# A change to a kernel

A Trainium2 kernel in raw Bass. Each change is traced through the code before it is run; then its result is given, and at the end why.

## The inputs

From the reference program:

~~~python
kernel_name = 'mk_hybrid_d1_jaxref_r8_f4bfc9'
~~~

The reference program's inputs, by name, type and shape:

~~~text
L0_attn_a_hidden_states: float32 [4, 512, 512]
L0_attn_a_Wqkv: float32 [1536, 512]
L0_attn_a_q_ln_w: float32 [512]
L0_attn_a_q_ln_b: float32 [512]
L0_attn_a_k_ln_w: float32 [512]
L0_attn_a_k_ln_b: float32 [512]
L0_attn_a_Wout: float32 [512, 512]
L0_attn_b_Wq: float32 [512, 512]
L0_attn_b_bq: float32 [512]
L0_attn_b_Wk: float32 [512, 512]
L0_attn_b_bk: float32 [512]
L0_attn_b_Wv: float32 [512, 512]
L0_attn_b_bv: float32 [512]
L0_attn_b_Wo: float32 [512, 512]
L0_attn_b_bo: float32 [512]
L0_ffn_gate_q: int32 [1376, 512]
L0_ffn_gate_scale: float32 [1376]
L0_ffn_gate_A: float32 [512, 32]
L0_ffn_gate_B: float32 [32, 1376]
L0_ffn_up_q: int32 [1376, 512]
L0_ffn_up_scale: float32 [1376]
L0_ffn_up_A: float32 [512, 32]
L0_ffn_up_B: float32 [32, 1376]
L0_ffn_down_q: int32 [512, 1376]
L0_ffn_down_scale: float32 [512]
L0_ffn_down_A: float32 [1376, 32]
L0_ffn_down_B: float32 [32, 512]
~~~

## The kernel

This version passes the check below. Parts that the changes do not touch are left out, as marked.

~~~python
from contextlib import ExitStack
import concourse.bass as bass
from concourse import mybir
F32 = mybir.dt.float32
F32R = mybir.dt.float32r
F16 = mybir.dt.float16
BF16 = mybir.dt.bfloat16
I32 = mybir.dt.int32
ALU = mybir.AluOpType
ACT = mybir.ActivationFunctionType
AX = mybir.AxisListType
RMAX = bass.bass_isa.ReduceOp.max
P = 128
B, S, D = 4, 512, 512
H, HD = 32, 16
I_FFN, RANK = 1376, 32
NT = S // P
NK = D // P
NC = -(-I_FFN // P)
IP = NC * P
CLIP = 8.0
EPS = 1e-5
LR_SCALE, Q_ZERO, Q_STEP = 0.02, 7.5, 0.005
X_SCALE = 2048.0
W_TOP = 30000.0
MASKED = -1e32
HPB = 4
UPH = NT
VW = 3 * HD + 1
BIG = 3e38
def program(nc, a, out):
    ctx = ExitStack()
    with ctx:
        def sb(name, shape, dt):
            return ctx.enter_context(nc.sbuf_tensor(name, shape, dt))
        sem_count = [0]
        phase_sems = []
        def sem_all(name):
            return ctx.enter_context(nc.semaphore(name))
        def sem(name):
            sem_count[0] += 1
            phase_sems.append(nc.alloc_semaphore(name=f"{name}_{sem_count[0]}"))
            return phase_sems[-1]
        def end_phase():
# ... lines 45 to 49 left out
            with nc.Block() as block:
                @block.sync
                def _(sp):
                    for first, end in runs:
                        sp.sem_clear(range(first, end))
# ... lines 55 to 57 left out
        bank = [ctx.enter_context(nc.psum_tensor(f"bank{i}", [P, 512], F32)) for i in range(8)]
        x = sb("x", [P, B * NT * D], F32)
        ident = sb("ident", [P, P], F32)
        gu_hi = sb("gu_hi", [P, NK, 2, IP], F16)
        gu_lo = sb("gu_lo", [P, NK, 2, IP], F16)
        down_dram = nc.dram_tensor("down_weights", (P, NC, D), F32).ap()
# ... lines 64 to 70 stand in the diff
            sem_count[0] += 1
            return local, [local.enter_context(nc.sbuf_tensor(f"{n}_{sem_count[0]}", s, d)) for n, s, d in specs]
        waits_over = sem_all("waits_over")
        def hold(engine, semaphore, value):
            engine.wait_ge(semaphore, value)
            engine.sem_inc(waits_over, 1)
        def rows(w):
            return w.rearrange("(k p) n -> p k n", p=P)
# ... lines 79 to 100 stand in the diff
            allmax = sem("all_reduced")
# ... lines 102 to 279 stand in the diff
                def _(act):
                    act.wait_ge(stat, 5)
                    for k in range(NK):
                        act.activation(qkv_hi[:, k, :], w_raw[:, k, :], ACT.Copy, scale=wsc).then_inc(hi, 1)
                @block.vector
                def _(dve):
                    dve.wait_ge(loaded, 16 * len(weights))
                    for k in range(NK):
# ... lines 288 to 307 stand in the diff
            end_phase()
        class Norm:
            def __init__(self, xn, x_hi, x_lo, stats):
                self.xn, self.x_hi, self.x_lo = xn, x_hi, x_lo
                self.raw = stats[:, 0:24].rearrange("p (i s) -> p i s", s=6)
# ... lines 313 to 323 left out
            def take_stats(self, dve, b, i):
                dve.bn_stats(self.raw[:, i, :], x[:, bass.ds((b * NT + i) * D, D)]).then_inc(self.stats, 1)
            def aggregate(self, dve, b):
                hold(dve, self.stats, b * NT + NT)
                for i in range(NT):
                    dve.bn_aggr(self.mv[:, i, :], self.raw[:, i, :]).then_inc(self.aggr, 1)
                dve.wait_ge(self.aggr, b * NT + NT)
                dve.tensor_scalar(self.var, self.mv[:, :, 1], EPS, None, ALU.add).then_inc(self.eps, 1)
            def scale(self, dve, b, i):
                if i == 0:
                    dve.wait_ge(self.inv, b + 1)
                dve.tensor_scalar(self.xn[:, i, :], x[:, bass.ds((b * NT + i) * D, D)], self.mv[:, i, 0:1],
                                  self.rstd[:, i:i + 1], ALU.subtract, ALU.mult).then_inc(self.xn_ready, 1)
# ... lines 337 to 342 left out
            def invert(self, pool, b):
                pool.wait_ge(self.eps, b + 1)
                pool.tensor_tensor(self.rstd, self.var, minus_half[:, 0:NT], ALU.pow).then_inc(self.inv, 1)
            def low(self, dve, b, k, src):
                dve.wait_ge(self.hi_done, b * NK + k + 1)
                dve.scalar_tensor_tensor(out=self.x_lo[:, k, :], in0=src[:], scalar=X_SCALE,
                                         in1=self.x_hi[:, k, :], op0=ALU.mult, op1=ALU.subtract)\
                    .then_inc(self.lo_done, 1)
            def high(self, act, b, k, src):
                act.wait_ge(self.turned, b * NK + k + 1)
                act.activation(self.x_hi[:, k, :], src[:], ACT.Copy, scale=X_SCALE).then_inc(self.hi_done, 1)
            def turn(self, pe, b, k, dst):
                pe.wait_ge(self.xn_ready, b * NT + NT)
# ... lines 356 to 362 stand in the diff
            UPP = 2 * UPH
            TRI = NT * (NT + 1) // 2 * P
            local, (qkv, v_parts, split_q, split_k, q_t, k_t, s_buf, p_hi, p_lo, head_bias, x_hi, x_lo,
                    xn, attn, stats) = arena(
                ("qk", [P, 2, NT, D], F32), ("v_parts", [P, NT, H, VW], BF16),
                ("split_q", [P, NT, P], F32R), ("split_k", [P, NT, P], F32R),
                ("q_t", [P, 2, S], F32R), ("k_t", [P, 2, S], F32R),
                ("s_buf", [P, TRI], F32), ("p_hi", [P, TRI], F16), ("p_lo", [P, TRI], F16),
                ("head_bias", [P, HPB, S], F32), ("x_hi", [P, NK, S], F16), ("x_lo", [P, NK, S], F16),
                ("xn", [P, NT, D], F32), ("attn", [P, NT, D], F32),
# ... lines 373 to 376 left out
            rsum = stats[:, 44:52]
            q_raw = stats[:, 52:100].rearrange("p (i s) -> p i s", s=6)
# ... lines 379 to 384 stand in the diff
            q_stats = sem("qk_bn_stats")
            q_aggr = sem("qk_bn_aggr")
# ... lines 387 to 428 left out
            PV_BANKS = (bank[5], bank[6])
# ... lines 430 to 449 left out
            UNIT_BANKS = (bank[0], bank[1], bank[7], bank[2], bank[3], bank[4])
            O_TURN_BANK, OUT_BANK = bank[5], bank[6]
# ... lines 452 to 457 stand in the diff
                        i, g = UNITS[u]
                        if u == 0:
# ... lines 460 to 463 left out
                        for k in range(NK):
                            for xs, ws in ((x_hi, qkv_hi), (x_lo, qkv_hi), (x_hi, qkv_lo)):
# ... lines 466 to 488 left out
                    def turn_probs(b, hg, n):
                        pe.wait_ge(p_ready, (b * GROUPS + hg) * UPB + n + 1)
                        wait(pe, lo_ready, block_of(b, hg, n) - 2)
                        src, dst = s_buf[:, block_span(n)], turned_probs(n)
# ... lines 493 to 561 left out
                        group(b, GROUPS - 1, last=True, prefetch=prefetch)
                    for k in range(NK):
# ... lines 564 to 569 stand in the diff
                            project(b + 1, u)
                        turn_out(b, 0)
# ... lines 572 to 579 left out
                def _(act):
                    def evacuate(b, u, dst):
                        act.wait_ge(proj, b * 12 + u + 1)
                        act.activation(dst, unit_bank(u)[:], ACT.Copy, scale=c_qkv).then_inc(evac, 1)
                    def values_of(b, i, between=None):
# ... lines 585 to 590 left out
                        act.copy(vv[:, :, 0:HD], tmp[:, 0, :].rearrange("p (h d) -> p h d", d=HD)).then_inc(v_h, 1)
# ... lines 592 to 594 left out
                    def copy_pair(b, hg, pp, g):
                        pair = (b * GROUPS + hg) * PAIRS + pp
                        wait(act, qk_turned, 2 * pair + g + 1)
                        act.copy((q_t, k_t)[g][:, pp % 2, :], TURN_BANK[:]).then_inc(qk_t_ready, 1)
                    def exps(b, hg, n):
                        unit = (b * GROUPS + hg) * UPB + n
                        wait(act, s_masked, unit + 1)
                        act.activation(s_buf[:, span(n)], s_buf[:, span(n)], ACT.Exp,
                                       bias=neg_max[:, n % 4:n % 4 + 1], scale=-1.0).then_inc(p_ready, 1)
                    def highs(b, hg, n):
                        wait(act, p_turned, block_of(b, hg, n) + 1)
                        wait(act, pv_done, block_of(b, hg, n) - 2)
                        act.copy(p_hi[:, block_span(n)], turned_probs(n)).then_inc(hi_ready, 1)
# ... lines 608 to 653 left out
                def _(dve):
# ... lines 655 to 662 left out
                    def finish_qk(b):
                        for u in range(QK_UNITS):
                            i, g = UNITS[u]
                            dst = qkv[:, g, i, :]
# ... lines 667 to 716 left out
                    def mask_max(b, hg, n):
# ... lines 718 to 725 left out
                        dve.tensor_tensor_reduce(out=s_buf[:, span(n)], in0=bank[n % 2][:, 0:w], in1=table,
                                                 scale=-1.0, scalar=BIG, op0=ALU.add, op1=ALU.min,
# ... lines 728 to 732 left out
                    def pair_sum(b, hg, pp):
                        wait(dve, pv_done, ((b * GROUPS + hg) * PAIRS + pp + 1) * 6)
                        src = PV_BANKS[pp % 2][:, 0:2 * NT * VW].rearrange("p (i v) -> p i v", v=VW)
                        dve.reciprocal(rsum, src[:, :, 3 * HD]).then_inc(r_ready, 1)
                        parts = src[:, :, 0:3 * HD].rearrange("p (h i) (t c) -> p h i c t", h=2, t=3)
                        for h in range(2):
                            dve.tensor_reduce(attn[:, :, bass.ds((hg * HPB + 2 * pp + h) * HD, HD)],
                                              parts[:, h], AX.X, ALU.add).then_inc(pv_sum, 1)
                    def pair_out(b, hg, pp):
# ... lines 742 to 746 left out
                        rs = rsum.rearrange("p (h i) -> p i h", h=2).unsqueeze(3).to_broadcast([P, NT, 2, HD])
                        dve.tensor_tensor(cols, cols, rs, ALU.mult).then_inc(o_ready, 1)
# ... lines 749 to 773 left out
                    def add_out(b, i):
# ... lines 775 to 777 left out
                        xt = x[:, bass.ds((b * NT + i) * D, D)]
                        dve.tensor_tensor(xt, OUT_BANK[:], xt, ALU.add).then_inc(x_added, 1)
# ... lines 780 to 782 left out
                            group(b, hg)
                        group(b, GROUPS - 1, last=True, prefetch=prefetch)
# ... lines 785 to 790 stand in the diff
                    with dve.Fori(0, B - 1) as b:
                        heads(b, True)
# ... lines 793 to 796 left out
                    heads(B - 1, False)
                    for i in range(NT):
# ... lines 799 to 804 stand in the diff
                    pool.wait_ge(ones, 1)
                    def gain(b, i):
                        pool.wait_ge(q_norm, b * 8 + 2 * i + 2)
                        for g in range(2):
                            pool.tensor_tensor(qkv[:, g, i, :], qkv[:, g, i, :], lnw[:, g, :], ALU.mult)\
# ... lines 810 to 814 left out
                    def split(b, hg, pp, g):
                        pair = (b * GROUPS + hg) * PAIRS + pp
                        wait(pool, qk_turned, 2 * pair + g - 1)
                        src = qkv[:, g, :, bass.ds((hg * HPB + 2 * pp) * HD, 2 * HD)]\
# ... lines 819 to 834 left out
                    def finish_qk(b):
                        norm.invert(pool, b)
                        if is_b:
                            hold(pool, norm.xn_ready, b * NT + NT)
                            for i in range(NT):
                                xt = x[:, bass.ds((b * NT + i) * D, D)]
                                pool.tensor_tensor(xt, xt, bias_out[:], ALU.add).then_inc(bo_added, 1)
                            hold(pool, evac, b * 12 + QK_UNITS)
                        else:
                            for i in range(NT):
                                hold(pool, q_eps, b * NT + i + 1)
                                pool.tensor_tensor(q_rstd[:, 2 * i:2 * i + 2], q_var[:, 2 * i:2 * i + 2],
                                                   minus_half[:, 0:2], ALU.pow).then_inc(q_inv, 1)
# ... lines 848 to 850 left out
                            hold(pool, q_done_v, b * 2 + 2)
                    def heads(b):
                        with pool.Fori(0, GROUPS) as hg:
                            for pp in range(PAIRS):
                                for g in range(2):
                                    split(b, hg, pp, g)
                                    if not is_b:
# ... lines 858 to 863 stand in the diff
                        finish_qk(b + 1)
                    heads(B - 1)
            local.close()
            end_phase()
        def ffn(last_layer):
            local, (xn, x_hi, x_lo, dn_hi, dn_lo, sig, hid, h_hi, h_lo, stats, w_down) = arena(
                ("xn", [P, NT, D], F32), ("fx_hi", [P, NK, S], F16), ("fx_lo", [P, NK, S], F16),
# ... lines 871 to 875 left out
            down_in = [sem("down_loaded") for _ in range(3)]
# ... lines 877 to 892 left out
            with nc.Block() as block:
                @block.tensor
                def _(pe):
# ... lines 896 to 904 left out
                    def contract(b, c, s, first=False, end=False):
                        pe.wait_ge(hlo, b * NC + c + 1)
# ... lines 907 to 944 left out
                def _(act):
                    def chunk(b, c, s, free=True):
                        act.wait_ge(gate_ready, b * NC + c + 1)
                        act.activation(sig[:, s, :], bank[4 + 2 * s][:], ACT.Silu, scale=c_gu[:]).then_inc(sig_ready, 1)
                        act.wait_ge(hid_ready, b * NC + c + 1)
                        if free:
                            act.wait_ge(down, b * NC + c - 1)
                        act.copy(h_hi[:, s, :], hid[:, s, :]).then_inc(hhi, 1)
                    def batch(b, begin, more):
                        if begin:
                            for k in range(NK):
                                norm.high(act, b, k, turn_banks[k])
                            for third, loaded in zip(thirds, down_in):
                                act.wait_ge(loaded, 16)
                                for c in third:
                                    act.copy(dn_hi[:, c, :], w_down[:, c, :]).then_inc(dhi, 1)
                        chunk(b, 0, 0, free=not begin)
                        chunk(b, 1, 1, free=not begin)
                        with act.Fori(0, PAIRS) as j:
                            for s in range(2):
                                chunk(b, 2 * j + 2 + s, s)
                        chunk(b, NC - 1, 0)
                        if more:
                            for k in range(NK):
                                norm.high(act, b + 1, k, turn_banks[k])
                    batch(0, True, True)
                    with act.Fori(1, B - 1) as b:
                        batch(b, False, True)
                    batch(B - 1, False, False)
                @block.vector
                def _(dve):
                    def chunk(b, c, s):
                        dve.wait_ge(sig_ready, b * NC + c + 1)
                        dve.wait_ge(up_ready, b * NC + c + 1)
                        dve.scalar_tensor_tensor(out=hid[:, s, :], in0=bank[5 + 2 * s][:], scalar=c_gu[:],
                                                 in1=sig[:, s, :], op0=ALU.mult, op1=ALU.mult)\
                            .then_inc(hid_ready, 1)
                        dve.wait_ge(hhi, b * NC + c + 1)
                        dve.tensor_tensor(h_lo[:, s, :], hid[:, s, :], h_hi[:, s, :].bitcast(F32), ALU.subtract)\
                            .then_inc(hlo, 1)
                    def batch(b, begin, more):
                        if begin:
                            norm.normalise(dve, b)
                            for k in range(NK):
                                norm.low(dve, b, k, turn_banks[k])
                            for c in range(NC):
                                dve.wait_ge(dhi, c + 1)
                                dve.tensor_tensor(dn_lo[:, c, :], w_down[:, c, :], dn_hi[:, c, :].bitcast(F32),
                                                  ALU.subtract).then_inc(dlo, 1)
                        chunk(b, 0, 0)
                        chunk(b, 1, 1)
                        if more:
                            norm.normalise(dve, b + 1)
                        with dve.Fori(0, PAIRS) as j:
                            for s in range(2):
                                chunk(b, 2 * j + 2 + s, s)
                        chunk(b, NC - 1, 0)
                        if more:
                            for k in range(NK):
                                norm.low(dve, b + 1, k, turn_banks[k])
                        dve.wait_ge(down, b * NC + NC)
                        for i in range(NT):
                            xt = x[:, bass.ds((b * NT + i) * D, D)]
                            dve.tensor_tensor(xt, bank[i][:], xt, ALU.add).then_inc(x_added, 1)
                    batch(0, True, True)
                    with dve.Fori(1, B - 1) as b:
                        batch(b, False, True)
                    batch(B - 1, False, False)
                @block.gpsimd
                def _(pool):
                    with pool.Fori(0, B) as b:
                        norm.invert(pool, b)
                @block.sync
                def _(sp):
                    for third, loaded in zip(thirds, down_in):
                        cs = slice(third[0], third[-1] + 1)
                        sp.dma_start(w_down[:, cs, :], down_dram[:, cs, :]).then_inc(loaded, 16)
                    if last_layer:
                        with sp.Fori(0, B) as b:
                            sp.wait_ge(x_added, b * NT + NT)
                            sp.dma_start(out_v[:, bass.ds(b * NT, NT), :], x_v[:, bass.ds(b * NT, NT), :])\
                                .then_inc(stored, 16)
# ... lines 1027 to 1055 stand in the diff
    import numpy as np
    import concourse.bacc as bacc
    from concourse.bass_utils import run_bass_kernel_spmd
# ... lines 1059 to 1093 left out
~~~

## The check

Each version is built for the chip and then run in the instruction-level simulator with its race detector on. The run must end, and the outputs must be finite and agree with the reference within bounds. A version can fail by a data race, a semaphore race, a deadlock, NaN or inf, wrong values, a read of memory that it has not written, or a refusal by the build. The simulator fills memory that was never written with NaN and refuses most reads of bytes that still belong to an earlier tile. The race detector takes semaphore waits and drains, with what follows from them, as order. Queue order serves between TensorE's matmuls and transposes, except in the row-tile case below; on another engine it does not order a compute instruction's write after an earlier compute instruction's read, whatever the distance. It also counts as data races, when nothing orders them, two engines on one PSUM bank and 32-partition quadrant, reads included; two matmuls from different row tiles of one tiling mode into one bank and quadrant; and two Pool instructions in which different Q7 cores both read or both write the same 16 partitions, the cores being counted from each operand's start partition. A wait on an engine's compute instruction covers its earlier compute instructions. Most reads of SBUF or PSUM bytes last written under another tensor's name are refused, padding included.

## Change 1, to the kernel above

~~~diff
--- before.py
+++ after.py
@@ -64,7 +64,7 @@
         minus_half = sb("minus_half", [P, 2 * NT], F32)
         c_gu = sb("c_gu", [P, 1], F32)
         small = sb("small", [P, 64], F32)
-        gmax, rmax, wsc, c_qkv, c_q = (small[:, i:i + 1] for i in range(5))
+        gmax, rmax, wsc, c_qkv, c_q, w_gu_scale = (small[:, i:i + 1] for i in range(6))
         chunk_max = small[:, 8:32]
         def arena(*specs):
             local = ExitStack()
@@ -79,22 +79,35 @@
         def bcast(v):
             return v.rearrange("(a n) -> a n", a=1).partition_broadcast(P)
         def prepare():
-            local, (w_down, q_raw, w_gu, scale_b, a_t, b_lr, q_down, scale_d, ad_t, bd_lr) = arena(
-                ("w_down", [P, NC, D], F32),
-                ("q_raw", [P, 2, I_FFN], I32), ("w_gu", [P, NK, 2, I_FFN], F32), ("scale_b", [P, 2, I_FFN], F32),
-                ("a_t", [RANK, 2, D], F32), ("b_lr", [RANK, 2, 512], F32),
-                ("q_down", [P, 2, D], I32), ("scale_d", [P, D], F32),
-                ("ad_t", [RANK, 2, P], F32), ("bd_lr", [RANK, D], F32))
-            loaded = sem("x_loaded")
-            small_in = sem("lowrank_loaded")
-            q_in = [sem("q_loaded_even"), sem("q_loaded_odd")]
-            qd_in = [sem("qd_loaded_even"), sem("qd_loaded_odd")]
-            blr_in = sem("b_lr_loaded")
-            ad_in = [sem("ad_loaded_even"), sem("ad_loaded_odd")]
+            local, (q_raw, w_gu, scale_b, scale_d, a_parts, b_parts, ad_parts, bd_parts) = arena(
+                ("q_raw", [P, 3, I_FFN], I32), ("w_gu", [P, NK, 2, I_FFN], F32), ("scale_b", [P, 2, I_FFN], F32),
+                ("scale_d", [P, D], F32), ("a_parts", [3 * RANK, 2, D], F32R),
+                ("b_parts", [3 * RANK, 2, I_FFN], F32R), ("ad_parts", [3 * RANK, I_FFN], F32R),
+                ("bd_parts", [3 * RANK, D], F32R))
+            def part(buffer, o, shape):
+                n = shape[0] * shape[1]
+                v = buffer[0:3 * RANK, o:o + n]
+                return v.rearrange("r (g c) -> r g c", g=shape[0])
+            gu_flat = w_gu[:].rearrange("p k g n -> p (k g n)")
+            a_raw = part(gu_flat, 4 * I_FFN, (2, D))
+            b_raw = part(gu_flat, 4 * I_FFN + 2 * D, (2, I_FFN))
+            x_room = x[:, NT * D:]
+            w_raw = x_room[:, 0:NK * 3 * D].rearrange("p (k n) -> p k n", k=NK)
+            down_ring = wo
+            ad_raw = part(gu_flat, 4 * I_FFN + 2 * D + 2 * I_FFN, (1, I_FFN))
+            bd_raw = down_ring[0:3 * RANK, 2, :]
+            x_in = sem("x_loaded")
+            scales_in = sem("scales_loaded")
+            q_in = [sem(f"q_loaded_{i}") for i in range(3)]
+            lr_in = [sem(f"lowrank_loaded_{i}") for i in range(3)]
+            lr_hi = sem("lowrank_hi")
+            lr_lo = sem("lowrank_parts")
+            qkv_in = sem("qkv_loaded")
             made = sem("identity_zeroed")
             ident_made = sem("identity_made")
             scaled = sem("scales_ready")
             deq = sem("dequantised")
+            deq_down = sem("down_dequantised")
             ab = sem("lowrank_product")
             summed = sem("weights_summed")
             maxed = sem("chunk_max_ready")
@@ -102,178 +115,213 @@
             stat = sem("weight_scale_steps")
             hi = sem("weight_hi")
             lo = sem("weight_lo")
+            lo_pool = sem("weight_lo_pool")
             padded = sem("pads_zeroed")
-            down_stored = sem("down_stored")
+            down_stored = [sem(f"down_stored_{i}") for i in range(3)]
+            qkv_maxed = sem("qkv_max")
+            qkv_allmax = sem("qkv_all_reduced")
+            qkv_stat = sem("qkv_scale_steps")
+            qkv_h = sem("qkv_hi_done")
+            qkv_l = sem("qkv_lo_done")
             NQ = 2 * NK
             pieces = [(0, 512), (512, 512), (1024, I_FFN - 1024)]
-            ab_units = [(g, p, k) for g in range(2) for p in range(3) for k in range(NK)]
+            ab_units = [(g, k, p) for g in range(2) for k in range(NK) for p in range(3)]
+            base = len(ab_units)
+            def down_rows(n):
+                return min(P, I_FFN - n * P)
+            def ring(c):
+                return c % 3 if c < NC - 1 else 3
             with nc.Block() as block:
                 @block.sync
                 def _(sp):
-                    sp.dma_start(scale_b[:, 0, :], bcast(a["gate_scale"])).then_inc(small_in, 16)
-                    sp.dma_start(scale_b[:, 1, :], bcast(a["up_scale"])).then_inc(small_in, 16)
-                    sp.dma_start(scale_d[:], bcast(a["down_scale"])).then_inc(small_in, 16)
-                    sp.dma_start(a_t[:, 0, :], a["gate_A_t"]).then_inc(small_in, 16)
-                    sp.dma_start(a_t[:, 1, :], a["up_A_t"]).then_inc(small_in, 16)
-                    sp.dma_start(bd_lr[:], a["down_B"]).then_inc(small_in, 16)
                     for n in range(NQ):
-                        src = rows(a["gate_q_t" if n < NK else "up_q_t"])
-                        if n >= 2:
-                            sp.wait_ge(deq, n - 1)
-                        sp.dma_start(q_raw[:, n % 2, :], src[:, n % NK, :]).then_inc(q_in[n % 2], 16)
-                    for n in range(NC):
-                        r = min(P, I_FFN - n * P)
-                        if n >= 2:
-                            sp.wait_ge(deq, NQ + n - 1)
-                        sp.dma_start(q_down[0:r, n % 2, :], a["down_q_t"][n * P:n * P + r, :])\
-                            .then_inc(qd_in[n % 2], 16)
-                    sp.dma_start(x[:].rearrange("p (t d) -> p t d", d=D),
-                                 a["x"].rearrange("(t p) d -> p t d", p=P)).then_inc(loaded, 16)
-                    sp.wait_ge(loaded, 16)
-                    sp.wait_ge(padded, 3)
-                    for n in range(NC):
-                        sp.wait_ge(summed, len(ab_units) + n + 1)
-                        sp.dma_start(down_dram[:, n, :], w_down[:, n, :]).then_inc(down_stored, 16)
-                    sp.wait_ge(down_stored, 16 * NC)
+                        if n >= 3:
+                            sp.wait_ge(deq, n - 2)
+                        sp.dma_start(q_raw[:, n % 3, :], rows(a["gate_q_t" if n < NK else "up_q_t"])[:, n % NK, :])\
+                            .then_inc(q_in[n % 3], 16)
+                    sp.dma_start(w_raw, rows(a["Wqkv_t"])).then_inc(qkv_in, 16)
+                    for c in range(NC):
+                        n, r = NQ + c, down_rows(c)
+                        if c < 3:
+                            sp.wait_ge(deq, n - 2)
+                        else:
+                            sp.wait_ge(deq_down, c - 2)
+                        sp.dma_start(q_raw[0:r, n % 3, 0:D], a["down_q_t"][c * P:c * P + r, :])\
+                            .then_inc(q_in[n % 3], 16)
+                    sp.dma_start(x[:, 0:NT * D].rearrange("p (t d) -> p t d", d=D),
+                                 a["x"].rearrange("(t p) d -> p t d", p=P)[:, 0:NT, :]).then_inc(x_in, 16)
+                    for c in range(NC):
+                        sp.wait_ge(summed, base + c + 1)
+                        sp.dma_start(down_dram[:, c, :], down_ring[:, ring(c), :]).then_inc(down_stored[c % 3], 16)
+                    sp.wait_ge(x_in, 16)
+                    for i in range(3):
+                        sp.wait_ge(down_stored[i], 16 * len(range(i, NC, 3)))
                 @block.gpsimd
                 def _(pool):
-                    pool.memset(minus_half[:], -0.5)
+                    pool.memset(minus_half[:], -0.5).then_inc(made, 1)
+                    pool.wait_ge(made, 1)
                     pool.memset(ident[:], 0.0).then_inc(made, 1)
-                    pool.wait_ge(made, 1)
+                    pool.wait_ge(made, 2)
                     pool.affine_select(out=ident[:], in_=ident[:], compare_op=ALU.not_equal, fill=1.0, base=0,
                                        pattern=[[-1, P]], channel_multiplier=1).then_inc(ident_made, 1)
+                    pool.wait_ge(ident_made, 1)
+                    second, third = slice(RANK, 2 * RANK), slice(2 * RANK, 3 * RANK)
+                    factors = []
+                    for g in range(2):
+                        factors += [(a_parts[second, g, :], a_raw[second, g, :]),
+                                    (b_parts[third, g, :], b_raw[third, g, :])]
+                    factors += [(ad_parts[second, :], ad_raw[second, 0, :]), (bd_parts[third, :], bd_raw[third, :])]
+                    for m, (parts, raw) in enumerate(factors):
+                        if m >= 1:
+                            pool.wait_ge(lr_lo, m)
+                        pool.wait_ge(lr_hi, m + 1)
+                        pool.tensor_tensor(parts, raw, parts.bitcast(F32), ALU.subtract).then_inc(lr_lo, 1)
+                    pool.wait_ge(lr_lo, 6)
                     pool.memset(gu_hi[:, :, :, I_FFN:IP], 0.0).then_inc(padded, 1)
                     pool.memset(gu_lo[:, :, :, I_FFN:IP], 0.0).then_inc(padded, 1)
                     pool.wait_ge(padded, 2)
-                    pool.memset(w_down[I_FFN - (NC - 1) * P:P, NC - 1, :], 0.0).then_inc(padded, 1)
+                    pool.memset(down_ring[down_rows(NC - 1):P, 3, :], 0.0).then_inc(padded, 1)
                     pool.wait_ge(padded, 3)
                     pool.wait_ge(stat, 1)
                     pool.partition_all_reduce(gmax, rmax, P, RMAX).then_inc(allmax, 1)
+                    pool.wait_ge(qkv_stat, 1)
+                    pool.partition_all_reduce(gmax, rmax, P, RMAX).then_inc(qkv_allmax, 1)
                 @block.tensor
                 def _(pe):
-                    pe.wait_ge(small_in, 96)
-                    for n, (g, p, k) in enumerate(ab_units):
+                    for n, (g, k, p) in enumerate(ab_units):
                         o, w = pieces[p]
-                        if k == 0:
-                            pe.wait_ge(blr_in, 16 * (3 * g + p + 1))
+                        if k == 0 and p == 0:
+                            pe.wait_ge(lr_lo, 2 * g + 2)
                         if n >= 8:
                             pe.wait_ge(summed, n - 7)
-                        pe.matmul(bank[n % 8][:, 0:w], a_t[:, g, k * P:(k + 1) * P], b_lr[:, (3 * g + p) % 2, 0:w],
+                        pe.matmul(bank[n % 8][:, 0:w], a_parts[:, g, k * P:(k + 1) * P], b_parts[:, g, o:o + w],
                                   start=True, stop=True).then_inc(ab, 1)
-                    base = len(ab_units)
-                    for n in range(NC):
-                        r = min(P, I_FFN - n * P)
-                        pe.wait_ge(ad_in[n % 2], 16 * (n // 2 + 1))
-                        pe.wait_ge(summed, base + n - 7)
-                        pe.matmul(bank[(base + n) % 8][0:r, :], ad_t[:, n % 2, 0:r], bd_lr[:],
+                    pe.wait_ge(lr_lo, 6)
+                    for c in range(NC):
+                        r = down_rows(c)
+                        pe.wait_ge(summed, base + c - 7)
+                        pe.matmul(bank[(base + c) % 8][0:r, :], ad_parts[:, c * P:c * P + r], bd_parts[:],
                                   start=True, stop=True).then_inc(ab, 1)
                 @block.scalar
                 def _(act):
+                    act.dma_start(scale_b[:, 0, :], bcast(a["gate_scale"])).then_inc(scales_in, 16)
+                    for g, w in enumerate(("gate", "up")):
+                        for m in range(3):
+                            rs = slice(m * RANK, (m + 1) * RANK)
+                            act.dma_start(a_raw[rs, g, :], a[w + "_A_t"]).then_inc(lr_in[g], 16)
+                            act.dma_start(b_raw[rs, g, :], a[w + "_B"]).then_inc(lr_in[g], 16)
+                    act.dma_start(scale_b[:, 1, :], bcast(a["up_scale"])).then_inc(scales_in, 16)
+                    act.dma_start(scale_d[:], bcast(a["down_scale"])).then_inc(scales_in, 16)
+                    for m in range(3):
+                        rs = slice(m * RANK, (m + 1) * RANK)
+                        act.dma_start(ad_raw[rs, 0, :], a["down_A_t"]).then_inc(lr_in[2], 16)
+                        act.dma_start(bd_raw[rs, :], a["down_B"]).then_inc(lr_in[2], 16)
                     for g in range(2):
-                        for p, (o, w) in enumerate(pieces):
-                            n = 3 * g + p
-                            if n >= 1:
-                                act.wait_ge(blr_in, 16 * n)
-                            if n >= 2:
-                                act.wait_ge(ab, NK * (n - 1))
-                            act.dma_start(b_lr[:, n % 2, 0:w], a["gate_B" if g == 0 else "up_B"][:, o:o + w])\
-                                .then_inc(blr_in, 16)
-                    for n in range(NC):
-                        r = min(P, I_FFN - n * P)
-                        if n >= 2:
-                            act.wait_ge(ab, len(ab_units) + n - 1)
-                        act.dma_start(ad_t[:, n % 2, 0:r], a["down_A_t"][:, n * P:n * P + r])\
-                            .then_inc(ad_in[n % 2], 16)
+                        act.wait_ge(lr_in[g], 96)
+                        act.copy(a_parts[:, g, :], a_raw[:, g, :]).then_inc(lr_hi, 1)
+                        act.copy(b_parts[:, g, :], b_raw[:, g, :]).then_inc(lr_hi, 1)
+                    act.wait_ge(lr_in[2], 96)
+                    act.copy(ad_parts[:], ad_raw[:, 0, :]).then_inc(lr_hi, 1)
+                    act.copy(bd_parts[:], bd_raw).then_inc(lr_hi, 1)
                     act.wait_ge(stat, 5)
+                    for k in (NK - 1, *range(NK - 1)):
+                        act.activation(gu_hi[:, k, :, 0:I_FFN], w_gu[:, k, :, :], ACT.Copy, scale=w_gu_scale)\
+                            .then_inc(hi, 1)
+                    act.wait_ge(qkv_stat, 5)
                     for k in range(NK):
-                        act.activation(gu_hi[:, k, :, 0:I_FFN], w_gu[:, k, :, :], ACT.Copy, scale=wsc)\
-                            .then_inc(hi, 1)
+                        act.activation(qkv_hi[:, k, :], w_raw[:, k, :], ACT.Copy, scale=wsc).then_inc(qkv_h, 1)
                 @block.vector
                 def _(dve):
-                    dve.wait_ge(small_in, 96)
-                    dve.tensor_scalar(scale_b[:], scale_b[:], Q_STEP, None, ALU.mult).then_inc(scaled, 1)
+                    def low(k):
+                        dve.scalar_tensor_tensor(out=gu_lo[:, k, :, 0:I_FFN], in0=w_gu[:, k, :, :],
+                                                 scalar=w_gu_scale, in1=gu_hi[:, k, :, 0:I_FFN],
+                                                 op0=ALU.mult, op1=ALU.subtract).then_inc(lo, 1)
+                    dve.wait_ge(scales_in, 48)
+                    for g in range(2):
+                        dve.tensor_scalar(scale_b[:, g, :], scale_b[:, g, :], Q_STEP, None, ALU.mult)\
+                            .then_inc(scaled, 1)
                     dve.tensor_scalar(scale_d[:], scale_d[:], Q_STEP, None, ALU.mult).then_inc(scaled, 1)
-                    dve.wait_ge(scaled, 2)
+                    dve.wait_ge(scaled, 3)
                     for n in range(NQ):
-                        dve.wait_ge(q_in[n % 2], 16 * (n // 2 + 1))
-                        dve.scalar_tensor_tensor(out=w_gu[:, n % NK, n // NK, :], in0=q_raw[:, n % 2, :],
-                                                 scalar=-Q_ZERO, in1=scale_b[:, n // NK, :],
+                        g, k = n // NK, n % NK
+                        dve.wait_ge(q_in[n % 3], 16 * (n // 3 + 1))
+                        if n == 2:
+                            dve.wait_ge(lr_lo, 5)
+                        dve.scalar_tensor_tensor(out=w_gu[:, k, g, :], in0=q_raw[:, n % 3, :],
+                                                 scalar=-Q_ZERO, in1=scale_b[:, g, :],
                                                  op0=ALU.add, op1=ALU.mult).then_inc(deq, 1)
-                    dve.wait_ge(deq, NQ)
-                    for n, (g, p, k) in enumerate(ab_units):
-                        o, w = pieces[p]
-                        dve.wait_ge(ab, n + 1)
-                        dve.scalar_tensor_tensor(out=w_gu[:, k, g, o:o + w], in0=bank[n % 8][:, 0:w],
-                                                 scalar=LR_SCALE, in1=w_gu[:, k, g, o:o + w],
+                        dve.wait_ge(deq, n + 1)
+                        for p, (o, w) in enumerate(pieces):
+                            m = 3 * n + p
+                            dve.wait_ge(ab, m + 1)
+                            dve.scalar_tensor_tensor(out=w_gu[:, k, g, o:o + w], in0=bank[m % 8][:, 0:w],
+                                                     scalar=LR_SCALE, in1=w_gu[:, k, g, o:o + w],
+                                                     op0=ALU.mult, op1=ALU.add).then_inc(summed, 1)
+                        dve.wait_ge(summed, 3 * n + 3)
+                        dve.tensor_reduce(chunk_max[:, n:n + 1], w_gu[:, k, g, :], AX.X, ALU.max,
+                                          apply_absolute_value=True).then_inc(maxed, 1)
+                    dve.wait_ge(maxed, NQ)
+                    weight_scale(dve, NQ, c_gu[:], stat, allmax, w_gu_scale)
+                    dve.wait_ge(qkv_in, 16)
+                    for k in range(NK):
+                        dve.tensor_reduce(chunk_max[:, k:k + 1], w_raw[:, k, :], AX.X, ALU.max,
+                                          apply_absolute_value=True).then_inc(qkv_maxed, 1)
+                    dve.wait_ge(qkv_maxed, NK)
+                    weight_scale(dve, NK, c_qkv, qkv_stat, qkv_allmax, wsc)
+                    dve.tensor_scalar(c_q, c_qkv, HD ** -0.5, None, ALU.mult).then_inc(qkv_stat, 1)
+                    for m, k in enumerate((NK - 1, *range(NK - 1))):
+                        dve.wait_ge(hi, m + 1)
+                        low(k)
+                    for c in range(NC):
+                        r = down_rows(c)
+                        if c >= 3:
+                            dve.wait_ge(down_stored[c % 3], 16 * (c // 3))
+                        if c == 0:
+                            dve.wait_ge(padded, 3)
+                        dve.wait_ge(q_in[(NQ + c) % 3], 16 * ((NQ + c) // 3 + 1))
+                        dve.scalar_tensor_tensor(out=down_ring[0:r, ring(c), :], in0=q_raw[0:r, (NQ + c) % 3, 0:D],
+                                                 scalar=-Q_ZERO, in1=scale_d[0:r, :],
+                                                 op0=ALU.add, op1=ALU.mult).then_inc(deq_down, 1)
+                        dve.wait_ge(deq_down, c + 1)
+                        dve.wait_ge(ab, base + c + 1)
+                        dve.scalar_tensor_tensor(out=down_ring[0:r, ring(c), :], in0=bank[(base + c) % 8][0:r, :],
+                                                 scalar=LR_SCALE, in1=down_ring[0:r, ring(c), :],
                                                  op0=ALU.mult, op1=ALU.add).then_inc(summed, 1)
-                    base = len(ab_units)
-                    for n in range(NC):
-                        r = min(P, I_FFN - n * P)
-                        dve.wait_ge(qd_in[n % 2], 16 * (n // 2 + 1))
-                        dve.scalar_tensor_tensor(out=w_down[0:r, n, :], in0=q_down[0:r, n % 2, :],
-                                                 scalar=-Q_ZERO, in1=scale_d[0:r, :],
-                                                 op0=ALU.add, op1=ALU.mult).then_inc(deq, 1)
-                        dve.wait_ge(deq, NQ + n + 1)
-                        dve.wait_ge(ab, base + n + 1)
-                        dve.scalar_tensor_tensor(out=w_down[0:r, n, :], in0=bank[(base + n) % 8][0:r, :],
-                                                 scalar=LR_SCALE, in1=w_down[0:r, n, :],
-                                                 op0=ALU.mult, op1=ALU.add).then_inc(summed, 1)
-                    dve.wait_ge(summed, base)
                     for k in range(NK):
-                        dve.tensor_reduce(chunk_max[:, k:k + 1], w_gu[:, k, :, :], AX.XY, ALU.max,
-                                          apply_absolute_value=True).then_inc(maxed, 1)
-                    dve.wait_ge(maxed, NK)
-                    weight_scale(dve, NK, c_gu[:], stat, allmax)
-                    for k in range(NK):
-                        dve.wait_ge(hi, k + 1)
-                        dve.scalar_tensor_tensor(out=gu_lo[:, k, :, 0:I_FFN], in0=w_gu[:, k, :, :], scalar=wsc,
-                                                 in1=gu_hi[:, k, :, 0:I_FFN], op0=ALU.mult, op1=ALU.subtract)\
-                            .then_inc(lo, 1)
+                        dve.wait_ge(qkv_h, k + 1)
+                        dve.scalar_tensor_tensor(out=qkv_lo[:, k, :], in0=w_raw[:, k, :], scalar=wsc,
+                                                 in1=qkv_hi[:, k, :], op0=ALU.mult, op1=ALU.subtract)\
+                            .then_inc(qkv_l, 1)
+                    dve.wait_ge(qkv_l, NK)
                     dve.wait_ge(lo, NK)
-                    dve.wait_ge(summed, base + NC)
+                    dve.wait_ge(qkv_stat, 6)
             local.close()
             end_phase()
-        def weight_scale(dve, n, undo, stat, allmax):
+        def weight_scale(dve, n, undo, stat, allmax, scale):
             dve.tensor_reduce(rmax, chunk_max[:, 0:n], AX.X, ALU.max).then_inc(stat, 1)
             dve.wait_ge(allmax, 1)
             dve.tensor_scalar(gmax, gmax, 1e-30, None, ALU.max).then_inc(stat, 1)
             dve.wait_ge(stat, 2)
-            dve.reciprocal(wsc, gmax).then_inc(stat, 1)
+            dve.reciprocal(scale, gmax).then_inc(stat, 1)
             dve.tensor_scalar(undo, gmax, 1.0 / (W_TOP * X_SCALE), None, ALU.mult).then_inc(stat, 1)
             dve.wait_ge(stat, 4)
-            dve.tensor_scalar(wsc, wsc, W_TOP, None, ALU.mult).then_inc(stat, 1)
+            dve.tensor_scalar(scale, scale, W_TOP, None, ALU.mult).then_inc(stat, 1)
             dve.wait_ge(stat, 5)
-        def prepare_attention(weights, w_out, is_b, masks, broadcasts):
+        def prepare_attention(weights):
             local, (w_raw,) = arena(("w_raw", [P, NK, 3 * D], F32))
             loaded = sem("qkv_loaded")
-            other = sem("other_loaded")
             maxed = sem("qkv_max")
             stat = sem("qkv_scale_steps")
             allmax = sem("qkv_all_reduced")
             hi = sem("qkv_hi_done")
             lo = sem("qkv_lo_done")
-            mask_step = sem("mask_step")
-            fixed = sem("broadcasts_scaled")
             with nc.Block() as block:
                 @block.sync
                 def _(sp):
                     for w, o in weights:
                         sp.dma_start(w_raw[:, :, o:o + w.shape[1]], rows(w)).then_inc(loaded, 16)
-                    sp.dma_start(wo[:], rows(w_out)).then_inc(other, 16)
-                    for dst, src, _ in broadcasts:
-                        sp.dma_start(dst, bcast(src)).then_inc(other, 16)
-                    sp.wait_ge(other, 16 * (1 + len(broadcasts)))
                 @block.gpsimd
                 def _(pool):
-                    if is_b:
-                        pool.memset(masks[:], 0.0).then_inc(mask_step, 1)
-                    else:
-                        pool.iota(masks[:], pattern=[[1, S]], base=-(S - P), channel_multiplier=-1,
-                                  allow_small_or_imprecise_dtypes=True).then_inc(mask_step, 1)
-                    pool.wait_ge(mask_step, 1)
-                    pool.affine_select(out=masks[:], in_=masks[:], compare_op=ALU.is_ge, fill=MASKED,
-                                       base=S - P, pattern=[[-1, S]], channel_multiplier=1).then_inc(mask_step, 1)
-                    pool.wait_ge(mask_step, 2)
                     pool.wait_ge(stat, 1)
                     pool.partition_all_reduce(gmax, rmax, P, RMAX).then_inc(allmax, 1)
                 @block.scalar
@@ -288,20 +336,13 @@
                         dve.tensor_reduce(chunk_max[:, k:k + 1], w_raw[:, k, :], AX.X, ALU.max,
                                           apply_absolute_value=True).then_inc(maxed, 1)
                     dve.wait_ge(maxed, NK)
-                    weight_scale(dve, NK, c_qkv, stat, allmax)
+                    weight_scale(dve, NK, c_qkv, stat, allmax, wsc)
                     dve.tensor_scalar(c_q, c_qkv, HD ** -0.5, None, ALU.mult).then_inc(stat, 1)
                     for k in range(NK):
                         dve.wait_ge(hi, k + 1)
                         dve.scalar_tensor_tensor(out=qkv_lo[:, k, :], in0=w_raw[:, k, :], scalar=wsc,
                                                  in1=qkv_hi[:, k, :], op0=ALU.mult, op1=ALU.subtract)\
                             .then_inc(lo, 1)
-                    dve.wait_ge(other, 16 * (1 + len(broadcasts)))
-                    n = 0
-                    for dst, _, factor in broadcasts:
-                        if factor != 1.0:
-                            dve.tensor_scalar(dst, dst, factor, None, ALU.mult).then_inc(fixed, 1)
-                            n += 1
-                    dve.wait_ge(fixed, n)
                     dve.wait_ge(lo, NK)
                     dve.wait_ge(stat, 6)
             local.close()
@@ -356,7 +397,7 @@
                 for i in range(NT):
                     t = pe.transpose(dst[:, i * P:(i + 1) * P], self.xn[:, i, k * P:(k + 1) * P], ident[:])
                 t.then_inc(self.turned, 1)
-        def attention(is_b, masks, lnw, slopes, bias_out):
+        def attention(is_b, w_out, masks, lnw, slopes, bias_out, broadcasts):
             GROUPS = H // HPB
             PAIRS = HPB // 2
             UPB = HPB * UPH
@@ -379,6 +420,11 @@
             q_mv = stats[:, 100:116].rearrange("p (i s) -> p i s", s=2)
             q_var = stats[:, 116:124]
             q_rstd = stats[:, 124:132]
+            wo_in = sem("wo_loaded")
+            rows_in = sem("broadcasts_loaded")
+            x_in = sem("x_rest_loaded")
+            mask_step = sem("mask_step")
+            row_scaled = sem("broadcasts_scaled")
             proj = sem("projected")
             evac = sem("qkv_bank_read")
             q_fixed = sem("qk_clipped")
@@ -452,6 +498,14 @@
             def unit_bank(u):
                 return UNIT_BANKS[u % len(UNIT_BANKS)]
             with nc.Block() as block:
+                @block.sync
+                def _(sp):
+                    for dst, src, _ in broadcasts:
+                        sp.dma_start(dst, bcast(src)).then_inc(rows_in, 16)
+                    if not is_b:
+                        sp.dma_start(x[:, NT * D:].rearrange("p (t d) -> p t d", d=D),
+                                     a["x"].rearrange("(t p) d -> p t d", p=P)[:, NT:, :]).then_inc(x_in, 16)
+                    sp.dma_start(wo[:], rows(w_out)).then_inc(wo_in, 16)
                 @block.tensor
                 def _(pe):
                     def project(b, u):
@@ -564,6 +618,7 @@
                         norm.turn(pe, 0, k, bank[4 + k])
                     for u in range(len(UNITS)):
                         project(0, u)
+                    hold(pe, wo_in, 16)
                     with pe.Fori(0, B - 1) as b:
                         heads(b, True)
                         for u in range(QK_UNITS):
@@ -785,6 +840,16 @@
                     norm.normalise(dve, 0)
                     for k in range(NK):
                         norm.low(dve, 0, k, bank[4 + k])
+                    dve.wait_ge(rows_in, 16 * len(broadcasts))
+                    n = 0
+                    for dst, _, factor in broadcasts:
+                        if factor != 1.0:
+                            dve.tensor_scalar(dst, dst, factor, None, ALU.mult).then_inc(row_scaled, 1)
+                            n += 1
+                    dve.wait_ge(row_scaled, n)
+                    dve.wait_ge(mask_step, 2)
+                    if not is_b:
+                        dve.wait_ge(x_in, 16)
                     finish_qk(0)
                     for i in range(NT):
                         finish_values(0, i)
@@ -799,6 +864,15 @@
                         add_out(B - 1, i)
                 @block.gpsimd
                 def _(pool):
+                    if is_b:
+                        pool.memset(masks[:], 0.0).then_inc(mask_step, 1)
+                    else:
+                        pool.iota(masks[:], pattern=[[1, S]], base=-(S - P), channel_multiplier=-1,
+                                  allow_small_or_imprecise_dtypes=True).then_inc(mask_step, 1)
+                    pool.wait_ge(mask_step, 1)
+                    pool.affine_select(out=masks[:], in_=masks[:], compare_op=ALU.is_ge, fill=MASKED,
+                                       base=S - P, pattern=[[-1, S]], channel_multiplier=1).then_inc(mask_step, 1)
+                    pool.wait_ge(mask_step, 2)
                     for i in range(NT):
                         t = pool.memset(v_parts[:, i, :, 3 * HD:VW], 1.0)
                     t.then_inc(ones, 1)
@@ -858,6 +932,7 @@
                                         if 2 * pp + g == 2:
                                             hold(pool, v_l, b * NT + NT)
                                         biases_of(b, hg, 2 * pp + g)
+                    pool.wait_ge(rows_in, 16 * len(broadcasts))
                     finish_qk(0)
                     with pool.Fori(0, B - 1) as b:
                         heads(b)
@@ -1027,29 +1102,28 @@
                         sp.wait_ge(stored, 16 * B)
             local.close()
             end_phase()
-        prepare()
         qkv_hi = sb("qkv_hi", [P, NK, 3 * D], F16)
         qkv_lo = sb("qkv_lo", [P, NK, 3 * D], F16)
         wo = sb("wo", [P, NK, D], F32)
+        prepare()
         phase = ExitStack()
         masks = phase.enter_context(nc.sbuf_tensor("masks", [P, S], F32))
         lnw = phase.enter_context(nc.sbuf_tensor("lnw", [P, 4, D], F32))
         slopes = phase.enter_context(nc.sbuf_tensor("slopes", [P, H], F32))
-        prepare_attention([(a["Wqkv_t"], 0)], a["Wout_t"], False, masks,
-                          [(lnw[:, 0, :], a["q_ln_w"], HD ** -0.5), (lnw[:, 1, :], a["k_ln_w"], 1.0),
-                           (lnw[:, 2, :], a["q_ln_b"], HD ** -0.5), (lnw[:, 3, :], a["k_ln_b"], 1.0),
-                           (slopes[:], a["alibi_slopes"], 1.0)])
-        attention(False, masks, lnw, slopes, None)
+        attention(False, a["Wout_t"], masks, lnw, slopes, None,
+                  [(lnw[:, 0, :], a["q_ln_w"], HD ** -0.5), (lnw[:, 1, :], a["k_ln_w"], 1.0),
+                   (lnw[:, 2, :], a["q_ln_b"], HD ** -0.5), (lnw[:, 3, :], a["k_ln_b"], 1.0),
+                   (slopes[:], a["alibi_slopes"], 1.0)])
         phase.close()
         ffn(False)
+        prepare_attention([(a["Wq_t"], 0), (a["Wk_t"], D), (a["Wv_t"], 2 * D)])
         phase = ExitStack()
         masks = phase.enter_context(nc.sbuf_tensor("masks_b", [P, S], F32))
         biases = phase.enter_context(nc.sbuf_tensor("biases", [P, 3, D], F32))
         bias_out = phase.enter_context(nc.sbuf_tensor("bias_out", [P, D], F32))
-        prepare_attention([(a["Wq_t"], 0), (a["Wk_t"], D), (a["Wv_t"], 2 * D)], a["Wo_t"], True, masks,
-                          [(biases[:, 0, :], a["bq"], HD ** -0.5), (biases[:, 1, :], a["bk"], 1.0),
-                           (biases[:, 2, :], a["bv"], 1.0), (bias_out[:], a["bo"], 1.0)])
-        attention(True, masks, biases, None, bias_out)
+        attention(True, a["Wo_t"], masks, biases, None, bias_out,
+                  [(biases[:, 0, :], a["bq"], HD ** -0.5), (biases[:, 1, :], a["bk"], 1.0),
+                   (biases[:, 2, :], a["bv"], 1.0), (bias_out[:], a["bo"], 1.0)])
         phase.close()
         ffn(True)
 def kernel(**inputs):
~~~

### Trace

1. The hunks in order.
- `small` gains column 5, `w_gu_scale`.
- The `prepare` arena is replaced: a three-slot `q_raw` and F32R `a_parts`, `b_parts`, `ad_parts`, `bd_parts`. The raw factors are views of `w_gu` and `wo`, `w_raw` is a view of `x`, and `down_ring` is `wo`.
- The semaphores change: `q_in` and `down_stored` become three each, and `lr_in`, `lr_hi`, `lr_lo`, `deq_down` and the qkv set are new.
- The engine programs of `prepare` are rewritten: sync, Pool, TensorE, ScalarE, VectorE.
- `weight_scale` takes its destination. `prepare_attention` loses the masks, broadcasts and `wo` load. `attention` gains them, plus the load of the rest of `x`.
- `qkv_hi`, `qkv_lo` and `wo` are allocated before `prepare()`.

2. Column 5 of `small`: `chunk_max` begins at column 8, and NQ = 8 entries fill columns 8 to 15. There is no overlap.

3. Space in `prepare`, in bytes per partition.
- Arena: q_raw 16512, w_gu 44032, scale_b 11008, scale_d 2048, a_parts 4096, b_parts 11008, ad_parts 5504, bd_parts 2048. The sum is 96256.
- Persistent: x 32768, ident 512, gu_hi and gu_lo 45056, small ones about 300, qkv_hi and qkv_lo 24576, wo 8192. The sum is about 111400.
- The total is about 207660 against the roughly 208 KiB (212992) that the Trainium skill's SBUF page gives. It fits by about 5.2 KiB.

4. Do the views fit? In `w_gu` (11008 words), `a_raw` starts at 5504 and takes 1024. `b_raw` runs from 6528 to 9280 and `ad_raw` from 9280 to 10656. `w_raw` needs 4*1536 = 6144 words and `x[:, NT*D:]` has 8192 - 2048 = 6144. Both are in bounds.

5. Does dequantising overwrite raw factors early? n = 0 writes words 0 to 1375 and n = 1 writes 2752 to 4127, both below 5504. n = 2 writes from 5504, after `dve.wait_ge(lr_lo, 5)`, which covers a and b for both g and ad. Pool's own `lr_hi` waits put ScalarE's reads before that too. The remaining raw factor, `bd_raw`, sits in `wo` slot 2, written only at c = 2. At c = 0 VectorE already waits `padded` 3, which Pool reaches after `lr_lo` 6.

6. The split product: ScalarE copies rounded values into all three bands. Pool then leaves raw minus rounded in band 2 of A and band 3 of B. A K = 96 matmul gives hi·hi + lo·hi + hi·lo, with both operands F32R. The bands start at partitions 32 and 64. The arithmetic is sound.

7. Each `lr_in[i]` gets 6 DMAs, 96 in all, and every wait is for 96. `scales_in` gets 3 DMAs, 48. The PSUM wait `summed, n-7` frees bank n % 8, and for the down part `base + c - 7` with base = 24 asks 17 at c = 0, freeing unit 16's bank 0. These counts agree.

8. The `q_raw` slots: load n reuses the slot of n - 3. For n = 3 the wait is `deq` 1, and for n = 8 (c = 0) it is `deq` 6, which is dequant 5. For c = 3 (n = 11) it is `deq_down` 1, which is down chunk 0. VectorE's target `16 * (n // 3 + 1)` matches the loads per slot. Reuse is ordered.

9. The `down_ring` slots: c = 3 reuses slot 0, so VectorE does `dve.wait_ge(down_stored[c % 3], 16 * (c // 3))`, that is `down_stored[0] >= 16`. Only the store of chunk 0 supplies it. Which queue issues that store, and where? It is the sync engine, in the second loop: `sp.wait_ge(summed, base + c + 1)` followed by `sp.dma_start(down_dram[:, c, :], ...)`.

10. The sync stream in order: eight weight loads, `w_raw`, a whole loop of eleven down loads, the `x` load, and only then the loop of stores. Its down-load waits are c = 0, 1, 2: `deq` 6, 7, 8; c = 3: `deq_down` 1; c = 4: 2; c = 5: 3; c = 6: 4. A wait stops that engine's stream, so nothing below load c = 6 is issued before `deq_down` reaches 4.

11. VectorE's side: c = 0, 1, 2 need no store. Each increments `deq_down`, bringing it to 3, and `summed` to 27. At c = 3 the wait on `down_stored[0]` precedes the instruction that would increment `deq_down` to 4.

12. Could another engine break the circle? `deq_down` is incremented only by the dequantise line on VectorE, and `down_stored` only by the sync stores; ScalarE, Pool and TensorE touch neither. Sync waits at load c = 6 for `deq_down` 4. VectorE waits at c = 3 for `down_stored[0]` 16, whose DMA is behind sync's wait. Neither can proceed, whatever the timing.

13. Is VectorE held earlier instead? Before the down loop it waits `hi`, `qkv_stat`, `allmax` and `qkv_in`. ScalarE supplies `hi` after `stat` 5, Pool answers both reductions, and the `w_raw` load is issued before the down loads. VectorE therefore reaches c = 3.

14. Could a race be reported first? `rmax` is rewritten after VectorE's `allmax` wait. The second reduction writes `gmax` after `qkv_stat` 1, which follows `stat` 5. `gu_hi` uses `w_gu_scale`, so the later write of `wsc` does not touch it. The Pool padding at rows 96 to 127 of slot 3 is disjoint from chunk 10's rows 0 to 95. None of these is unordered.

15. The later hunks. The rest of `x` goes into bytes read earlier as `w_raw`, a phase earlier, and VectorE waits `x_in` before batch 1. TensorE holds `wo_in` before `heads`. VectorE and Pool wait `rows_in`. The body of `end_phase` is partly left out; nothing here rests on it, because the first phase does not end.

16. Weighing: the cycle in steps 10 to 12 holds on every schedule and lies in the first phase. No operand refusal or earlier race was found, and space fits narrowly. The forecast is a deadlock between the sync queue and VectorE in the down-weight loop of `prepare`.

Verdict before the run: it deadlocks (chance of passing: 3 in 100).

### Result

The version deadlocked.

~~~text
DeadlockException: Deadlock detected!
simulate(): machine quiescent with 5 timeline(s) still parked — deadlock:
  Core 0: SP waits for DVE, DVE waits for SP.
  The program has branches, so an instruction said to be still to come may never run.
  Core 0: SP is stuck at I-79 (DMACopy, kernel.py:149): down_dequantised_17 (Sem116) is 3 and must be >= 4. DVE I-409 (TensorScalarPtr, kernel.py:282) would add 1, but comes 1 instruction after I-408, where DVE is stuck; 7 more instructions would add to it.
  Core 0: DVE is stuck at I-408 (EventSemaphore, just before kernel.py:282): down_stored_0_27 (Sem126) is 0 and must be >= 16. SP I-90 (DMACopy, kernel.py:155) would add 16, but comes 6 instructions after I-79, where SP is stuck; 3 more instructions would add to it.
  Core 0: PL is stuck at I-480 (EventSemaphore, just after kernel.py:188): barrier_Pool_Activation_PE_DVE_SP_gather (Sem96) is 2 and must be >= 4. SP I-477 (Drain, just before kernel.py:54) would add 1, but comes 20 instructions after I-79, where SP is stuck; 45 more instructions would add to it.
  Core 0: ACT is stuck at I-472 (EventSemaphore, just after kernel.py:232): barrier_Pool_Activation_PE_DVE_SP_release (Sem97) is 0 and must be >= 1. PL I-481 (EventSemaphore) would add 4, but comes 1 instruction after I-480, where PL is stuck; 11 more instructions would add to it.
  ... the rest is left out
~~~

## Trying a fix

Steps 9 to 12 found this circle. The message gives SP at load c = 6, where down_dequantised_17 is 3 of 4, and DVE at chunk 3, where down_stored_0_27 is 0 of 16; the PL and ACT lines are only the barrier behind them. A repair has to issue the store of chunk c - 3 between load c and load c + 1.

~~~diff
--- before.py
+++ after.py
@@ -149,7 +149,11 @@
                         sp.dma_start(q_raw[0:r, n % 3, 0:D], a["down_q_t"][c * P:c * P + r, :])\
                             .then_inc(q_in[n % 3], 16)
+                        if c >= 3:
+                            sp.wait_ge(summed, base + c - 2)
+                            sp.dma_start(down_dram[:, c - 3, :], down_ring[:, ring(c - 3), :])\
+                                .then_inc(down_stored[c % 3], 16)
                     sp.dma_start(x[:, 0:NT * D].rearrange("p (t d) -> p t d", d=D),
                                  a["x"].rearrange("(t p) d -> p t d", p=P)[:, 0:NT, :]).then_inc(x_in, 16)
-                    for c in range(NC):
+                    for c in range(NC - 3, NC):
                         sp.wait_ge(summed, base + c + 1)
                         sp.dma_start(down_dram[:, c, :], down_ring[:, ring(c), :]).then_inc(down_stored[c % 3], 16)
~~~

Load c and store c - 3 now need only chunk c - 3, and VectorE's chunk c needs only those two, so every wait points backwards. Chunks 0 to 7 are stored in the load loop and 8 to 10 after it, which keeps the final totals of 64, 64 and 48. Each store follows the wait on its semaphore's earlier count. Space is unchanged. The remaining risk is a fault in the later phases, which the deadlock hid, or in left-out lines. Chance of passing: 82 in 100.

The patched version passed the check.

The run confirms that interleaving the stores cures the deadlock without undoing the ring; the patched version was not run on a chip. The load of `x` now also waits for chunk 7's sum, which moving it above the loop would avoid. Two statements are too strong. VectorE's chunk c also needs `dve.wait_ge(ab, base + c + 1)`. The store need not stand between loads c and c + 1: store 0 could follow load 5.

## Why change 1 failed

A wait holds back every later instruction of the same stream, as the message bears out. Before the change `w_down` held all `NC` chunks, so VectorE waited for no store, and a store loop behind all the loads was harmless. The Trainium skill, on debugging hangs, names an unsatisfiable set of semaphore waits as a usual cause, so a chip would hang too; not run there.

The trace in hindsight. The forecast was right, and steps 9 to 12 decided it. Recounted: `summed` stops at 24 + 3 = 27 and the arena sums to 96256 bytes, as the trace has them. Step 5's "written only at c = 2" is loose, since slot 2 of the ring is first written at c = 2 and again at c = 5 and 8. Step 13's doubt, whether VectorE is held earlier, is settled by the message. The space fit of step 3 is settled too, since the program was built and simulated. Step 15 read the later hunks, which the deadlocked run never reached; the patched version ran through them and passed, so the deadlock hid no second fault that this check finds.

To carry over. When a change turns a whole-size buffer into a ring drained by stores, check on the issuing queue that the store freeing a slot comes before any wait for a count that the engine filling the ring reaches only by refilling that slot or later.
